# Token-routed experts, then a quantised gated feed-forward with ternary weights

A Trainium2 kernel in raw Bass, and a series of changes to it. Each change is traced through the code, then its result is given.

The kernel runs five engine programs, ordered by hand-placed semaphores. The first phase walks 19 slots of 128 tokens: PE multiplies each slot by its expert matrix twice from split fp16 operands, ACT and DVE form the activation between the two products, and SP transposes the operands by DMA. Alongside, twelve weight chunks pass through eight `STAGE` slots: ACT sums absolute values, Pool scales to integers in place, DVE clips to -1..1 into `w_tern`, and SP transposes the chunk into `WT`. `S1`, the upper four slots, first holds the expert matrices, and the four down chunks reuse the lower four slots. The second phase normalises and quantises each of the 16 token tiles and runs gate, up and down products from `WT`.

## The inputs

The reference program's inputs, by name, type and shape:

~~~text
x: float32 [4, 512, 512]
itok_BxS_13_99985: int32 [4, 512]
ctx_2048: float32 [4, 512, 512]
L0_ffn_w_gate: float32 [2048, 512]
L0_ffn_w_up: float32 [2048, 512]
L0_ffn_w_down: float32 [512, 2048]
L0_ffn_ln_weight: float32 [2048]
~~~

## The kernel

This version passes the check below. Parts that the changes do not touch are left out, as marked.

~~~python
from contextlib import ExitStack
import concourse.bass as bass
from concourse import mybir
ALU = mybir.AluOpType
ACT = mybir.ActivationFunctionType
AXX = mybir.AxisListType.X
F32 = mybir.dt.float32
F16 = mybir.dt.float16
BF16 = mybir.dt.bfloat16
I16 = mybir.dt.int16
I32 = mybir.dt.int32
ABSMAX = bass.bass_isa.ReduceOp.absmax
SUM = bass.bass_isa.ReduceOp.add
P = 128
LN_EPS = 1e-5
RMS_EPS = 1e-6
QUANT_EPS = 1e-5
QMAX = 127.0
VOCAB = 25000
XN_SCALE = 2.0**10
def routed_experts_then_quantised_ffn(
    nc: bass.Bass,
# ... lines 23 to 30 left out
):
    T, D = x.shape
    E = experts.shape[0]
    F = w_gate.shape[0]
    KC = D // P
    NT = T // P
    NX = E - 1
    NS = NX + NT
    CPP = T // P
    NC = F // D
    FK = F // P
    PER_EXPERT = VOCAB // E
    CE = 2 * KC * D
    WCH = 2048
    WN = D * F // P // WCH
    assert (T, D, E, F) == (2048, 512, 4, 2048) and experts.shape[1] == D and WN == 4
    ctx = ExitStack()
    with ctx:
        def sb(name, shape, dt):
            return ctx.enter_context(nc.sbuf_tensor(name, shape, dt))
        def sem(name):
            return ctx.enter_context(nc.semaphore(name))
        X1 = sb("X1", [P, NT * D], F32)
        CT = sb("CT", [P, E * CE], F16)
        WT = sb("WT", [P, 3 * D * F // P], BF16)
        STAGE = sb("STAGE", [P, 2 * WN * WCH], F32)
        xn = sb("xn", [P, D], F32)
        xhl = [sb(f"xhl{i}", [P, 2 * D], F16) for i in range(2)]
        xT = [sb(f"xT{i}", [P, 2 * KC, P], F16) for i in range(2)]
        g_a = sb("g_a", [P, D], F32)
        h_a = sb("h_a", [P, D], F32)
        hhl = [sb(f"hhl{i}", [P, 2 * D], F16) for i in range(2)]
        hT = [sb(f"hT{i}", [P, 2 * KC, P], F16) for i in range(2)]
        w_tern = [sb(f"w_tern{i}", [P, WCH], BF16) for i in range(2)]
        half_neg = sb("half_neg", [P, 1], F32)
        idx = sb("idx", [P, NS], I32)
        mask = sb("mask", [P, NS], F32)
        off_i = sb("off_i", [1, NS], I32)
        tau_i = sb("tau_i", [1, NX], I32)
        sc = sb("sc", [P, 8], F32)
        C_SCALE, Z_SCALE, H_SCALE, Y_SCALE, IR, IB, RR, BB = (sc[:, i:i + 1] for i in range(8))
        nsq = sb("nsq", [P, 8], F32)
        bits = sb("bits", [P, 2], I32)
        st = sb("st", [P, 2, 6], F32)
        mv = sb("mv", [P, 4, 2], F32)
        ve = sb("ve", [P, 4], F32)
        rx = sb("rx", [P, 4], F32)
        wsum = sb("wsum", [P, 3 * WN], F32)
        wtot = sb("wtot", [P, 3 * WN], F32)
        wmean = sb("wmean", [P, 3], F32)
        wscale = sb("wscale", [P, 3], F32)
        wq127 = sb("wq127", [P, 3], F32)
        up0, down0 = F * D // P, 2 * F * D // P
        Wf = WT[:, up0:3 * up0].bitcast(F32)
        down_f = WT[:, down0:down0 + 8192].bitcast(F32)
        x_extra = [down_f[:, b * D:(b + 1) * D] for b in range(NX)]
        y_extra = [down_f[:, 4096 - (b + 1) * D:4096 - b * D] for b in range(NX)]
        at = [0]
        def start(cols, dt=F32):
            n = cols if dt in (F32, I32) else (cols + 1) // 2
            a = Wf[:, at[0]:at[0] + n]
            at[0] += n
            assert at[0] <= up0 // 2
            return a if dt == F32 else a.bitcast(dt)
        ident = start(P)
        ltri = start(P, BF16)
        ones = start(P, BF16)
        iota_i = start(P, I32)
        iota_p = start(P)
        iota_h = iota_p[:, 0:NT]
        tpos_i = start(CPP, I32)
        tpos = start(CPP)
        row_i = start(NT, I32)
        row = start(NT)
        tile0_i = start(NT + 1, I32)
        tile0 = start(NT + 1)
        tok = start(CPP, I32)
        PAD = CPP // 2
        ge = start(NX * CPP, BF16).rearrange("p (b c) -> p b c", b=NX)
# ... lines 110 to 116 left out
        rank = start(CPP)
        rank_i = start(CPP, I32)
        hi_i = start(CPP, I32)
        lo_i = start(CPP, I32)
        lo_hot = start(CPP * P, F16).rearrange("p (c l) -> p c l", c=CPP)
        hi_f = start(CPP * NT).rearrange("p (c h) -> p c h", c=CPP)
# ... lines 123 to 131 left out
        xsum = start(NX * 2)
        S1 = STAGE[:, WN * WCH:]
        lnw = S1[:, 0:F]
        h = S1[:, F:2 * F]
# ... lines 136 to 138 left out
        qx = [x_rest[:, i * D:(i + 1) * D] for i in range(2)]
        qxT = [x_rest[:, (2 + i) * D:(3 + i) * D].rearrange("p (k t) -> p k t", k=KC) for i in range(2)]
        S0 = STAGE[:, 0:WN * WCH]
        hw = [S0[:, i * F:(i + 1) * F] for i in range(2)]
        qi = S0[:, 2 * F:2 * F + F // 2].bitcast(I16)
# ... lines 144 to 149 left out
        g_b = [g_a[:, :], h_a[:, :]]
        oidx = sb("oidx", [P, 2], I32)
        stb = sb("stb", [P, 2, 6], F32)
        mvb = sb("mvb", [P, 2, 2], F32)
        sx = sb("sx", [P, 2, 10], F32)
        sh = sb("sh", [P, 2, 13], F32)
        psum = ctx.enter_context(nc.psum_tensor("psum", [P, 8 * 512], F32))
# ... lines 157 to 162 left out
        NB = len(ct_ps)
        tok_in = sem("tok_in")
        ctx_in = [sem(f"ctx_in{e}") for e in range(E)]
        x_in = [sem(f"x_in{s}") for s in range(NS)]
        w_in = [sem(f"w_in{c}") for c in range(3 * WN)]
        lnw_in = sem("lnw_in")
        consts = sem("consts")
# ... lines 170 to 180 left out
        scale_ok = sem("scale_ok")
        ct_ps_ok = sem("ct_ps_ok")
        ct_hi = sem("ct_hi")
        ct_lo = sem("ct_lo")
        ln_bn = sem("ln_bn")
        ln_mv = sem("ln_mv")
        ln_ve = sem("ln_ve")
        ln_r = sem("ln_r")
        xn_ok = sem("xn_ok")
        xh_ok = sem("xh_ok")
        xl_ok = sem("xl_ok")
        xT_ok = [sem(f"xT_ok{i}") for i in range(2)]
        z_ok = sem("z_ok")
        g_ok = sem("g_ok")
        h_ok = sem("h_ok")
        hh_ok = sem("hh_ok")
        hl_ok = sem("hl_ok")
        hT_ok = [sem(f"hT_ok{i}") for i in range(2)]
        y_ok = sem("y_ok")
        added = sem("added")
        merged = sem("merged")
        w_abs = sem("w_abs")
        w_tot = sem("w_tot")
        w_mean = sem("w_mean")
        w_int = sem("w_int")
        w_q = sem("w_q")
        wT_ok = [sem(f"wT_ok{i}") for i in range(2)]
        b_bn = sem("b_bn")
        b_mv = sem("b_mv")
        b_ve = sem("b_ve")
        b_r = sem("b_r")
        b_neg = sem("b_neg")
        b_xc = sem("b_xc")
        b_max = sem("b_max")
        b_inv = sem("b_inv")
        b_f = sem("b_f")
        b_a = sem("b_a")
        b_gu = sem("b_gu")
        b_xi = sem("b_xi")
        b_q = sem("b_q")
        b_qT = [sem(f"b_qT{i}") for i in range(2)]
        gate_ok = sem("gate_ok")
        gu_ok = sem("gu_ok")
        gs_ok = sem("gs_ok")
        hb_ok = sem("hb_ok")
        sq_ok = sem("sq_ok")
        hw_ok = sem("hw_ok")
        hm_ok = sem("hm_ok")
        p_v = sem("p_v")
        p_r = sem("p_r")
        p_rk = sem("p_rk")
        v_m = sem("v_m")
        v_i = sem("v_i")
        v_f = sem("v_f")
        p_a = sem("p_a")
        p_d = sem("p_d")
        qi_ok = sem("qi_ok")
        q_ok = sem("q_ok")
        qT_ok = [sem(f"qT_ok{i}") for i in range(2)]
        d_ok = sem("d_ok")
        res_ok = sem("res_ok")
        oidx_ok = sem("oidx_ok")
        out_ok = [sem(f"out_ok{i}") for i in range(2)]
        stood_apart = sem("stood_apart")
        block = ctx.enter_context(nc.Block())
        def w_chunk(c):
            a = (c % (2 * WN)) * WCH
            return STAGE[:, a:a + WCH]
        def w_dram(c):
            w, j = divmod(c, WN)
            if w < 2:
                return (w_gate, w_up)[w][j * D:(j + 1) * D, :].rearrange("(c p) h -> p c h", p=P)
            return w_down[j * P:(j + 1) * P, :]
        def load(eng, c, parts=range(4)):
            for i in parts:
                if c < 2 * WN:
                    part = slice(i * WCH // D // 4, (i + 1) * WCH // D // 4)
                    to = w_chunk(c).rearrange("p (c h) -> p c h", h=D)[:, part, :]
                    eng.dma_start(to, w_dram(c)[:, part, :]).then_inc(w_in[c], 16)
                else:
                    part = slice(i * WCH // 4, (i + 1) * WCH // 4)
                    eng.dma_start(w_chunk(c)[:, part], w_dram(c)[:, part]).then_inc(w_in[c], 16)
        def x_rows(s):
            return x_extra[s] if s < NX else X1[:, (s - NX) * D:(s - NX + 1) * D]
        ABS = {1 + c: c for c in range(3 * WN)}
        QUANT = {5 + c if c < 3 * WN - 2 else NS - 3 * WN + c: c for c in range(3 * WN)}
        LOAD = {c - 2: c for c in range(2, 2 * WN)} | {c - WN * 2 + 7: c for c in range(2 * WN, 3 * WN)}
        EXPERT_ORDER = [1, 2, 3, 0]
        def live(u):
            return not isinstance(u, int) or 0 <= u < NT
        def past(u, n):
            return not isinstance(u, int) or u >= n
        def col(t, c, n=1):
            return t[:, c:c + n]
        def apart(eng, u):
            if not isinstance(u, int):
                eng.sem_inc(stood_apart, 1)
        @block.sync
        def _(sp):
            sp.dma_start(tok, token_ids.rearrange("(p c) -> p c", p=P)).then_inc(tok_in, 16)
            for e in EXPERT_ORDER:
                sp.dma_start(S1[:, e * KC * D:(e + 1) * KC * D].rearrange("p (j d) -> p j d", j=KC),
                             experts[e].rearrange("(j p) d -> p j d", p=P)).then_inc(ctx_in[e], 16)
            def slot_xT(s):
                sp.wait_ge(xh_ok, s + 1)
                sp.wait_ge(xl_ok, s + 1)
                if s >= 2:
                    sp.wait_ge(z_ok, s - 1)
                sp.dma_start_transpose(out=xT[s % 2][:, :, :], in_=xhl[s % 2][:, :]).then_inc(xT_ok[s % 2], 16)
            def slot_hT(s):
                sp.wait_ge(hh_ok, s + 1)
                sp.wait_ge(hl_ok, s + 1)
                if s >= 2:
                    sp.wait_ge(y_ok, s - 1)
                sp.dma_start_transpose(out=hT[s % 2][:, :, :], in_=hhl[s % 2][:, :]).then_inc(hT_ok[s % 2], 16)
            def weights_T(c):
                sp.wait_ge(w_q, c + 1)
                if c == 3 * WN - 2:
                    sp.wait_ge(merged, NX)
                sp.dma_start_transpose(
                    out=WT[:, c * WCH:(c + 1) * WCH].rearrange("p (b t) -> p b t", b=WCH // P),
                    in_=w_tern[c % 2][:, :]).then_inc(wT_ok[c % 2], 16)
            def tile_qxT(u, par):
                sp.wait_ge(b_q, u + 1)
                apart(sp, u)
                if past(u, 2):
                    sp.wait_ge(gu_ok, NC * (u - 1))
                    apart(sp, u)
                sp.dma_start_transpose(out=qxT[par], in_=qx[par]).then_inc(b_qT[par], 16)
            def tile_qT(u, par):
                sp.wait_ge(q_ok, u + 1)
                apart(sp, u)
                if past(u, 2):
                    sp.wait_ge(d_ok, u - 1)
                    apart(sp, u)
                else:
                    sp.wait_ge(y_ok, NS)
                sp.dma_start_transpose(out=qT[par], in_=qh).then_inc(qT_ok[par], 16)
            sp.wait_ge(x_in[2], 16)
            load(sp, 0)
            slot_xT(0)
            load(sp, 1)
            slot_xT(1)
            for t in range(NS + 1):
                if t + 2 < NS:
                    slot_xT(t + 2)
                if t < NS:
                    slot_hT(t)
                if t - 1 in QUANT:
                    weights_T(QUANT[t - 1])
            sp.dma_start(lnw, ln_weight.partition_broadcast(P)).then_inc(lnw_in, 16)
            tile_qxT(0, 0)
            def step(u, par):
                if live(u + 1):
                    tile_qxT(u + 1, 1 - par)
                if live(u - 1):
                    tile_qT(u - 1, 1 - par)
            for u in range(2):
                step(u, u % 2)
            with sp.Fori(2, NT - 3, 2) as u:
                step(u, 0)
                step(u + 1, 1)
            for u in range(NT - 2, NT + 1):
                step(u, u % 2)
            for i in range(2):
                sp.wait_ge(out_ok[i], 16 * NT // 2)
        @block.gpsimd
        def _(pool):
            nc.gpsimd.memset(half_neg[:, :], -0.5).then_inc(consts, 1)
            nc.gpsimd.iota(tpos_i, [[1, CPP]], base=0, channel_multiplier=CPP).then_inc(consts, 1)
            nc.gpsimd.iota(iota_i, [[1, P]], base=0, channel_multiplier=0).then_inc(consts, 1)
            nc.gpsimd.iota(row_i, [[P, NT]], base=0, channel_multiplier=1).then_inc(consts, 1)
            nc.gpsimd.iota(tile0_i, [[P, NT + 1]], base=0, channel_multiplier=0).then_inc(consts, 1)
            nc.gpsimd.memset(ones, 1.0).then_inc(consts, 1)
            nc.gpsimd.memset(ltri, 1.0).then_inc(consts, 1)
            nc.gpsimd.memset(ident, 0.0).then_inc(consts, 1)
# ... lines 357 to 361 left out
            def gather(s):
                nc.gpsimd.indirect_dma_start(x_rows(s), None, x,
                                             bass.IndirectOffsetOnAxis(ap=idx[:, s:s + 1], axis=0)
                                             ).then_inc(x_in[s], 16)
            def slot_r(s):
                pool.wait_ge(ln_ve, s + 1)
                if s >= 4:
                    pool.wait_ge(xn_ok, s - 3)
                nc.gpsimd.tensor_tensor(col(rx, s % 4), col(ve, s % 4), half_neg[:, :], ALU.pow).then_inc(ln_r, 1)
            def slot_xl(s):
                pool.wait_ge(xh_ok, s + 1)
                nc.gpsimd.tensor_tensor(xhl[s % 2][:, D:], xn[:, :], xhl[s % 2][:, 0:D], ALU.subtract).then_inc(xl_ok, 1)
# ... lines 374 to 389 left out
            for t in range(NS + 1):
                if t + 3 < NS:
                    slot_r(t + 3)
                for _ in range(2 if t < 8 else 0):
                    if gathered[0] < NS:
                        gather(gathered[0])
# ... lines 396 to 398 left out
                if t in QUANT:
                    c = QUANT[t]
                    pool.wait_ge(w_mean, c // WN + 1)
                    nc.gpsimd.tensor_scalar(w_chunk(c).bitcast(I32), w_chunk(c), col(wscale, c // WN), 0.0,
                                            ALU.mult, ALU.add).then_inc(w_int, 1)
                if t + 1 in QUANT and QUANT[t + 1] % WN == 0:
                    c = QUANT[t + 1]
                    pool.wait_ge(w_abs, c + WN)
                    nc.gpsimd.partition_all_reduce(wtot[:, c:c + WN], wsum[:, c:c + WN], P, SUM).then_inc(w_tot, 1)
            def x_scalars(u, par):
                pool.wait_ge(b_ve, u + 1)
                nc.gpsimd.tensor_tensor(sx[:, par, 1:2], sx[:, par, 0:1], half_neg[:, :], ALU.pow).then_inc(b_r, 1)
                pool.wait_ge(b_r, 2 * u + 1)
                apart(pool, u)
                nc.gpsimd.tensor_scalar(sx[:, par, 2:3], sx[:, par, 1:2], QMAX / QUANT_EPS, 0.0,
                                        ALU.mult, ALU.add).then_inc(b_r, 1)
# ... lines 415 to 425 left out
            def weigh(u, par, c):
                pool.wait_ge(hb_ok, NC * u + c + 1)
                if past(u, 2):
                    pool.wait_ge(qi_ok, u - 1)
                nc.gpsimd.tensor_tensor(hw[par][:, c * D:(c + 1) * D], h[:, c * D:(c + 1) * D],
                                        lnw[:, c * D:(c + 1) * D], ALU.mult).then_inc(hw_ok, 1)
# ... lines 432 to 468 left out
            def step(u, par):
                if live(u - 1):
                    h_scalars(u - 1, 1 - par)
                if live(u):
                    weigh(u, par, 0)
                    weigh(u, par, 1)
                if live(u - 1):
                    h_steps(u - 1, 1 - par)
                if live(u):
                    weigh(u, par, 2)
                if live(u + 2):
                    x_scalars(u + 2, par)
                if live(u + 1):
                    x_steps(u + 1, 1 - par)
                if live(u):
                    weigh(u, par, 3)
                if live(u - 3):
                    scatter(u - 3, 1 - par)
# ... lines 487 to 490 left out
                step(u + 1, 1)
            for u in range(NT - 2, NT + 3):
                step(u, u % 2)
        @block.scalar
        def _(act):
            for n, e in enumerate(EXPERT_ORDER):
                act.wait_ge(ctx_in[e], 16)
                if n:
                    act.wait_ge(nsq_ok, n)
                nc.scalar.activation(CTf[:, 0:KC * D], S1[:, e * KC * D:(e + 1) * KC * D], ACT.Square,
                                     accum_out=col(nsq, e)).then_inc(nsq_ok, 1)
            act.wait_ge(scale_ok, 1)
            act.wait_ge(nsq_ok, E)
            def slot_xh(s):
                act.wait_ge(xn_ok, s + 1)
                if s >= 2:
                    act.wait_ge(xT_ok[s % 2], 16 * (s // 2))
                nc.scalar.activation(xhl[s % 2][:, 0:D], xn[:, :], ACT.Copy).then_inc(xh_ok, 1)
            for g in range(E * KC):
                e, k = EXPERT_ORDER[g // KC], g % KC
                act.wait_ge(ct_ps_ok, g + 1)
                a = e * CE + k * D
                nc.scalar.activation(CT[:, a:a + D], ct_ps[g % NB], ACT.Copy, scale=C_SCALE).then_inc(ct_hi, 1)
                if g in (4, 5):
                    slot_xh(g - 4)
            def load_part(t, part):
                if t in LOAD:
                    if part == 0 and LOAD[t] >= 2 * WN:
                        act.wait_ge(w_q, LOAD[t] - 2 * WN + 1)
                    load(act, LOAD[t], (part,))
            for t in range(NS):
                load_part(t, 0)
                if t + 2 < NS:
                    slot_xh(t + 2)
                act.wait_ge(z_ok, t + 1)
                if t:
                    act.wait_ge(h_ok, t)
                nc.scalar.activation(g_a[:, :], z_ps[t % 2], ACT.Silu, scale=Z_SCALE).then_inc(g_ok, 1)
                load_part(t, 1)
                act.wait_ge(h_ok, t + 1)
                if t >= 2:
                    act.wait_ge(hT_ok[t % 2], 16 * (t // 2))
                nc.scalar.activation(hhl[t % 2][:, 0:D], h_a[:, :], ACT.Copy).then_inc(hh_ok, 1)
                load_part(t, 2)
                if t in ABS:
                    c = ABS[t]
                    act.wait_ge(w_in[c], 64)
                    if c:
                        act.wait_ge(w_abs, c)
                    nc.scalar.activation(w_junk, w_chunk(c), ACT.Abs, accum_out=col(wsum, c)).then_inc(w_abs, 1)
                load_part(t, 3)
            def tile_xc(u, par):
                act.wait_ge(b_neg, u + 1)
                if past(u, 1):
                    act.wait_ge(b_xi, u)
                nc.scalar.activation(xc, X1[:, bass.ds(u * D, D)], ACT.Identity, bias=sx[:, par, 5:6]).then_inc(b_xc, 1)
            def tile_xi(u, par):
                act.wait_ge(b_f, u + 1)
                if past(u, 1):
                    act.wait_ge(b_q, u)
                nc.scalar.activation(xi, xc, ACT.Copy, scale=sx[:, par, 9:10]).then_inc(b_xi, 1)
            def silu(u, par, c):
                act.wait_ge(gate_ok, NC * u + c + 1)
                if past(u, 1) or c >= 2:
                    act.wait_ge(hb_ok, NC * u + c - 1)
                nc.scalar.activation(g_b[c % 2], gate_ps[c % 2], ACT.Silu, scale=sx[:, par, 6:7]).then_inc(gs_ok, 1)
            def square(u, par, half):
                act.wait_ge(hb_ok, NC * u + 2 * (half + 1))
                if past(u, 1) or half:
                    act.wait_ge(sq_ok, 2 * u + half)
                if past(u, 2):
                    act.wait_ge(p_v, u - 1)
                nc.scalar.activation(junk, h[:, half * F // 2:(half + 1) * F // 2], ACT.Square,
                                     accum_out=sh[:, par, half:half + 1]).then_inc(sq_ok, 1)
            def tile_qi(u, par):
                act.wait_ge(v_f, u + 1)
                if past(u, 1):
                    act.wait_ge(q_ok, u)
                nc.scalar.activation(qi, hw[par], ACT.Copy, scale=sh[:, par, 12:13]).then_inc(qi_ok, 1)
# ... lines 570 to 574 left out
            act.wait_ge(y_ok, NS)
            act.wait_ge(w_q, 3 * WN)
            def step(u, par):
                if live(u - 1):
                    square(u - 1, 1 - par, 1)
                if live(u):
                    act.wait_ge(b_gu, u + 1)
                    silu(u, par, 0)
                if live(u + 1):
                    tile_xi(u + 1, 1 - par)
                if live(u):
                    silu(u, par, 1)
                if live(u - 1):
                    tile_qi(u - 1, 1 - par)
                if live(u):
                    silu(u, par, 2)
                if live(u + 2):
                    tile_xc(u + 2, par)
                if live(u):
                    silu(u, par, 3)
                    square(u, par, 0)
# ... lines 596 to 603 left out
        def _(pe):
            pe.wait_ge(consts, 10)
            pe.wait_ge(rowtot_ok, 1)
            nc.tensor.matmul(sort_ps[:, 0:4], ltri, rowtot, start=True, stop=True)
            nc.tensor.matmul(sort_ps[:, 4:8], ones, rowtot, start=True, stop=True).then_inc(cross_ok, 1)
            def transpose_group(g):
                e, k = EXPERT_ORDER[g // KC], g % KC
                if k == 0:
                    pe.wait_ge(ctx_in[e], 16)
                if g >= NB:
                    pe.wait_ge(ct_lo, g - NB + 1)
                for j in range(KC):
                    a = (e * KC + j) * D + k * P
                    last = nc.tensor.transpose(ct_ps[g % NB][:, j * P:(j + 1) * P], S1[:, a:a + P], ident)
                last.then_inc(ct_ps_ok, 1)
            for g in range(NB):
                transpose_group(g)
            pe.wait_ge(hot_ok, 1)
            for c in range(CPP):
                last = nc.tensor.matmul(inv_ps[:, 0:NT], lo_hot[:, c, :], hi_tok[:, c, :],
                                        start=(c == 0), stop=(c == CPP - 1))
            last.then_inc(inv_ok, 1)
            for g in range(NB, E * KC):
                transpose_group(g)
            pe.wait_ge(off_ok, 1)
            def product(ps, rows, off):
                n = 0
                for k in range(KC):
                    for part, cpart in ((0, 0), (0, 1), (1, 0)):
                        n += 1
                        last = nc.tensor.matmul(ps, rows[:, part * KC + k, :],
                                                CT[:, bass.ds(off + (cpart * KC + k) * D, D)],
                                                start=(n == 1), stop=(n == 3 * KC))
                return last
            def slot_z(s, par):
                off = pe.value_load(off_i[0:1, bass.ds(s, 1)], min_val=0, max_val=(E - 1) * CE)
                pe.wait_ge(xT_ok[par], 8 * (s - par) + 16)
                if past(s, 2):
                    pe.wait_ge(h_ok, s - 1)
                product(z_ps[par], xT[par], off).then_inc(z_ok, 1)
            def slot_y(s, par):
                off = pe.value_load(off_i[0:1, bass.ds(s, 1)], min_val=0, max_val=(E - 1) * CE)
                pe.wait_ge(hT_ok[par], 8 * (s - par) + 16)
                if past(s, 2):
                    pe.wait_ge(added, s - 1)
                product(y_ps[par], hT[par], off).then_inc(y_ok, 1)
            for t in range(5):
                if t <= 2:
                    pe.wait_ge(ct_lo, (2 * NB - 1, 2 * NB, E * KC)[t])
                slot_z(t, t % 2)
                if t >= 2:
                    slot_y(t - 2, t % 2)
            with pe.Fori(5, NS - 1, 2) as t:
                slot_z(t, 1)
                slot_y(t - 2, 1)
# ... lines 659 to 662 left out
            def gate_up(u, par, c):
                if c == 0:
                    pe.wait_ge(b_qT[par], 8 * (u - par) + 16)
                for w, ps, done in ((0, gate_ps, gate_ok), (1, up_ps, gu_ok)):
                    if w == 0 and (past(u, 1) or c >= 2):
                        pe.wait_ge(hb_ok, NC * u + c - 1)
                    block_w = WT[:, w * up0 + c * WCH:w * up0 + (c + 1) * WCH].rearrange(
                        "p (c k i) -> p k c i", c=WCH // D, k=KC)
                    for k in range(KC):
                        last = nc.tensor.matmul(ps[c % 2].rearrange("p (c i) -> p c i", i=P), qxT[par][:, k, :],
                                                block_w[:, k, :, :], start=(k == 0), stop=(k == KC - 1))
                    last.then_inc(done, 1)
            def down(u, par, part):
                if part == 0:
                    pe.wait_ge(qT_ok[par], 8 * (u - par) + 16)
                    if past(u, 2):
                        pe.wait_ge(res_ok, u - 1)
                rows_w = WT[:, down0:].rearrange("p (c k i) -> p k c i", c=KC, k=FK)
                for k in range(part * FK // NC, (part + 1) * FK // NC):
                    last = nc.tensor.matmul(d_ps[par].rearrange("p (c i) -> p c i", i=P), qT[par][:, k, :],
                                            rows_w[:, k, :, :], start=(k == 0), stop=(k == FK - 1))
                if part == NC - 1:
                    last.then_inc(d_ok, 1)
            def step(u, par):
                if live(u):
                    gate_up(u, par, 0)
                if live(u - 3):
                    down(u - 3, 1 - par, NC - 1)
                for c in range(1, NC):
                    if live(u):
                        gate_up(u, par, c)
                    if live(u - 2):
                        down(u - 2, par, c - 1)
            for i in range(2):
                pe.wait_ge(wT_ok[i], 16 * WN)
            pe.wait_ge(w_abs, 3 * WN)
            for u in range(2):
                step(u, u)
            for i in range(2):
                pe.wait_ge(wT_ok[i], 16 * 3 * WN // 2)
            pe.wait_ge(added, NS)
            for u in range(2, 4):
                step(u, u % 2)
            with pe.Fori(4, NT - 1, 2) as u:
                step(u, 0)
                step(u + 1, 1)
            for u in range(NT, NT + 3):
                step(u, u % 2)
        @block.vector
        def _(dve):
            done = [0]
            def link(ins):
                done[0] += 1
                ins.then_inc(chain, 1)
                dve.wait_ge(chain, done[0])
            def bc(ap, n):
                return ap.unsqueeze(2).to_broadcast([P, ap.shape[1], n])
            for s in scan:
                nc.vector.memset(s[:, :, 0:PAD], 0.0).then_inc(consts_f, 1)
            nc.vector.memset(rowtot, 0.0).then_inc(consts_f, 1)
            dve.wait_ge(consts, 8)
            for a, b in ((tpos, tpos_i), (iota_p, iota_i), (row, row_i), (tile0, tile0_i)):
                nc.vector.tensor_copy(a, b).then_inc(consts_f, 1)
            dve.wait_ge(consts_f, 7)
            dve.wait_ge(tok_in, 16)
# ... lines 728 to 787 left out
            link(nc.vector.tensor_scalar(sc[:, 1:2], sc[:, 0:1], 2.0**-80, 2.0**80, ALU.max, ALU.min))
            b_int = sc[:, 1:2].bitcast(I32)
            nc.vector.tensor_scalar(bits[:, 0:1], b_int, 24, 23, ALU.logical_shift_right, ALU.logical_shift_left).then_inc(chain, 1)
            nc.vector.tensor_scalar(bits[:, 1:2], b_int, 23, 23, ALU.logical_shift_right, ALU.logical_shift_left).then_inc(chain, 1)
# ... lines 792 to 812 left out
            def group_lo(g):
                e, k = EXPERT_ORDER[g // KC], g % KC
                a = e * CE + k * D
                dve.wait_ge(ct_hi, g + 1)
                nc.vector.scalar_tensor_tensor(CT[:, a + KC * D:a + (KC + 1) * D], ct_ps[g % NB], C_SCALE,
                                               CT[:, a:a + D], ALU.mult, ALU.subtract).then_inc(ct_lo, 1)
            def slot_stats(s):
# ... lines 820 to 832 left out
            def slot_xn(s):
                dve.wait_ge(ln_r, s + 1)
                if s:
                    dve.wait_ge(xh_ok, s)
                    dve.wait_ge(xl_ok, s)
                nc.vector.tensor_scalar(xn[:, :], x_rows(s), mv[:, s % 4, 0:1], col(rx, s % 4),
                                        ALU.subtract, ALU.mult).then_inc(xn_ok, 1)
            def slot_add(s):
                dve.wait_ge(y_ok, s + 1)
                dve.wait_ge(xn_ok, s + 1)
                if s < NX:
                    nc.vector.tensor_scalar(y_extra[s], y_ps[s % 2], col(mask, s), None, ALU.mult).then_inc(added, 1)
                else:
                    nc.vector.scalar_tensor_tensor(x_rows(s), y_ps[s % 2], col(mask, s), x_rows(s),
                                                   ALU.mult, ALU.add).then_inc(added, 1)
# ... lines 848 to 857 left out
            slot_stats(2)
            for g in range(6, E * KC):
                group_lo(g)
            link(nc.vector.tensor_tensor(t1, er, ei, ALU.subtract))
# ... lines 862 to 869 left out
            nc.vector.tensor_scalar(mask[:, 0:NX], xsum[:, 0:NX], Y_SCALE, None, ALU.mult).then_inc(mask_ok, 1)
            link(nc.vector.tensor_scalar(gt, gt, -1.0, 1.0, ALU.mult, ALU.add))
            link(nc.vector.tensor_reduce(xsum[:, NX:], gt[:, :, 1:NT], AXX, ALU.add))
            link(nc.vector.tensor_scalar(tau_i[:, :], xsum[0:1, NX:], float(D), None, ALU.mult))
            dve.wait_ge(mask_ok, 2)
            for t in range(NS + 3):
                if t + 2 < NS:
                    slot_xn(t + 2)
                if t + 3 < NS:
                    slot_stats(t + 3)
                if t < NS:
                    dve.wait_ge(g_ok, t + 1)
                    if t:
                        dve.wait_ge(hh_ok, t)
                        dve.wait_ge(hl_ok, t)
                    nc.vector.scalar_tensor_tensor(h_a[:, :], z_ps[t % 2], H_SCALE, g_a[:, :],
                                                   ALU.mult, ALU.mult).then_inc(h_ok, 1)
                if t >= 3:
                    slot_add(t - 3)
                if t < NS:
                    dve.wait_ge(hh_ok, t + 1)
                    nc.vector.tensor_tensor(hhl[t % 2][:, D:], h_a[:, :], hhl[t % 2][:, 0:D], ALU.subtract).then_inc(hl_ok, 1)
                if t - 1 in QUANT:
                    c = QUANT[t - 1]
                    dve.wait_ge(w_int, c + 1)
                    if c >= 2:
                        dve.wait_ge(wT_ok[c % 2], 16 * (c // 2))
                    nc.vector.tensor_scalar(w_tern[c % 2][:, :], w_chunk(c).bitcast(I32), 1.0, -1.0,
                                            ALU.min, ALU.max).then_inc(w_q, 1)
                if t + 1 in QUANT and QUANT[t + 1] % WN == 0:
                    w = QUANT[t + 1] // WN
                    dve.wait_ge(w_tot, w + 1)
                    link(nc.vector.tensor_reduce(col(wmean, w), wtot[:, w * WN:(w + 1) * WN], AXX, ALU.add))
                    link(nc.vector.tensor_scalar(col(wmean, w), col(wmean, w), 1.0 / (D * F), QUANT_EPS,
                                                 ALU.mult, ALU.max))
                    link(nc.vector.tensor_scalar(col(wq127, w), col(wmean, w), 1.0 / QMAX, None, ALU.mult))
                    nc.vector.reciprocal(col(wscale, w), col(wmean, w)).then_inc(w_mean, 1)
                if t == NS - 2:
                    dve.wait_ge(xn_ok, NS)
                    dve.wait_ge(added, t - 2)
                    for b in range(NX):
                        if b:
                            dve.wait_ge(merged, b)
                        tau = dve.value_load(tau_i[0:1, b:b + 1], min_val=0, max_val=(NT - 1) * D)
                        tile = X1[:, bass.ds(tau, D)]
                        nc.vector.tensor_tensor(tile, tile, y_extra[b], ALU.add).then_inc(merged, 1)
                    dve.wait_ge(merged, NX)
            def tile_stats(u, par):
                if past(u, 2):
                    dve.wait_ge(b_mv, u - 1)
                nc.vector.bn_stats(stb[:, par, :], X1[:, bass.ds(u * D, D)]).then_inc(b_bn, 1)
            def tile_mean(u, par):
                dve.wait_ge(b_bn, u + 1)
                if past(u, 2):
                    dve.wait_ge(b_xc, u - 1)
                apart(dve, u)
                nc.vector.bn_aggr(mvb[:, par, :], stb[:, par, :]).then_inc(b_mv, 1)
            def tile_var(u, par):
                dve.wait_ge(b_mv, u + 1)
                if past(u, 2):
                    dve.wait_ge(b_r, 2 * (u - 1))
                nc.vector.tensor_scalar(sx[:, par, 5:6], mvb[:, par, 0:1], -1.0, None, ALU.mult).then_inc(b_neg, 1)
                nc.vector.tensor_scalar(sx[:, par, 0:1], mvb[:, par, 1:2], LN_EPS, None, ALU.add).then_inc(b_ve, 1)
            def tile_max(u, par):
                dve.wait_ge(b_xc, u + 1)
                if past(u, 2):
                    dve.wait_ge(b_a, u - 1)
                nc.vector.tensor_reduce(sx[:, par, 4:5], xc, AXX, ALU.max, apply_absolute_value=True).then_inc(b_max, 1)
            def tile_inv(u, par):
                dve.wait_ge(b_max, u + 1)
                nc.vector.reciprocal(sx[:, par, 8:9], sx[:, par, 4:5]).then_inc(b_inv, 1)
            def tile_factor(u, par):
                dve.wait_ge(b_inv, u + 1)
                dve.wait_ge(b_r, 2 * (u + 1))
                nc.vector.tensor_scalar(sx[:, par, 9:10], sx[:, par, 8:9], QMAX, sx[:, par, 2:3],
                                        ALU.mult, ALU.min).then_inc(b_f, 1)
            def tile_qx(u, par):
                dve.wait_ge(b_xi, u + 1)
                if past(u, 2):
                    dve.wait_ge(b_qT[par], 8 * (u - par))
                nc.vector.tensor_copy(qx[par], xi).then_inc(b_q, 1)
# ... lines 951 to 958 left out
            def hidden_max(u, par, half):
                dve.wait_ge(hw_ok, NC * u + 2 * (half + 1))
                if past(u, 2):
                    dve.wait_ge(v_m, u - 1)
                nc.vector.tensor_reduce(sh[:, par, 5 + half:6 + half], hw[par][:, half * F // 2:(half + 1) * F // 2],
                                        AXX, ALU.max, apply_absolute_value=True).then_inc(hm_ok, 1)
            def hidden_both(u, par):
                s = sh[:, par, :]
                dve.wait_ge(hm_ok, 2 * (u + 1))
                if past(u, 2):
                    dve.wait_ge(p_a, 2 * (u - 1))
                nc.vector.tensor_tensor(s[:, 7:8], s[:, 5:6], s[:, 6:7], ALU.max).then_inc(v_m, 1)
            def hidden_inv(u, par):
                s = sh[:, par, :]
                dve.wait_ge(v_m, u + 1)
                nc.vector.reciprocal(s[:, 8:9], s[:, 7:8]).then_inc(v_i, 1)
            def hidden_factor(u, par):
                s = sh[:, par, :]
                dve.wait_ge(v_i, u + 1)
                dve.wait_ge(p_rk, u + 1)
                nc.vector.tensor_scalar(s[:, 12:13], s[:, 8:9], QMAX, s[:, 4:5], ALU.mult, ALU.min).then_inc(v_f, 1)
            def hidden_q(u, par):
                dve.wait_ge(qi_ok, u + 1)
                if past(u, 1):
                    dve.wait_ge(qT_ok[1 - par], 8 * (u + par))
                nc.vector.tensor_copy(qh, qi).then_inc(q_ok, 1)
            def result(u, par):
                dve.wait_ge(d_ok, u + 1)
                dve.wait_ge(p_d, u + 1)
                if past(u, 2):
                    dve.wait_ge(out_ok[par], 8 * (u - par))
                nc.vector.scalar_tensor_tensor(res[par], d_ps[par], sh[:, par, 11:12], X1[:, bass.ds(u * D, D)],
                                               ALU.mult, ALU.add).then_inc(res_ok, 1)
            dve.wait_ge(added, NS)
            dve.wait_ge(w_q, 2 * WN)
            tile_stats(0, 0)
            tile_stats(1, 1)
# ... lines 996 to 1005 left out
            tile_factor(1, 1)
            dve.wait_ge(w_q, 3 * WN)
            dve.wait_ge(y_ok, NS)
            def step(u, par):
                if live(u):
                    hidden(u, par, 0)
                if live(u + 2):
                    tile_stats(u + 2, par)
                if live(u - 1):
                    hidden_max(u - 1, 1 - par, 1)
                if live(u + 2):
                    tile_mean(u + 2, par)
                if live(u - 1):
                    hidden_both(u - 1, 1 - par)
                if live(u + 2):
                    tile_var(u + 2, par)
                if live(u - 1):
                    hidden_inv(u - 1, 1 - par)
                    hidden_factor(u - 1, 1 - par)
                if live(u):
                    hidden(u, par, 1)
                if live(u + 1):
                    tile_qx(u + 1, 1 - par)
                if live(u - 3):
                    result(u - 3, 1 - par)
                if live(u):
                    hidden(u, par, 2)
                if live(u + 2):
                    tile_max(u + 2, par)
                if live(u - 1):
                    hidden_q(u - 1, 1 - par)
                if live(u + 2):
                    tile_inv(u + 2, par)
                if live(u):
                    hidden(u, par, 3)
                    hidden_max(u, par, 0)
                if live(u + 2):
                    tile_factor(u + 2, par)
# ... lines 1044 to 1050 left out
def kernel(x, itok_BxS_13_99985, ctx_2048, L0_ffn_w_gate, L0_ffn_w_up, L0_ffn_w_down, L0_ffn_ln_weight):
# ... lines 1052 to 1066 left out
    args = [nc.dram_tensor(n, a.shape, mybir.dt.from_np(a.dtype), kind="ExternalInput").ap() for n, a in arrays.items()]
    args.append(nc.dram_tensor("out_dram", rows.shape, mybir.dt.from_np(rows.dtype), kind="ExternalOutput").ap())
# ... lines 1069 to 1072 left out
~~~

## The check

Each version is built for the chip and then run in the instruction-level simulator with its race detector on. The run must end, and the outputs must be finite and agree with the reference within bounds. A version can fail by a data race (a PSUM bank conflict among them), a semaphore race, a deadlock, NaN or inf, wrong values, a read of memory that it has not written, or a refusal by the build. The simulator fills memory that was never written with NaN and refuses most reads of bytes that still belong to an earlier tile.

## Change 1, to the kernel above

~~~diff
--- before.py
+++ after.py
@@ -251,15 +251,6 @@
             if w < 2:
                 return (w_gate, w_up)[w][j * D:(j + 1) * D, :].rearrange("(c p) h -> p c h", p=P)
             return w_down[j * P:(j + 1) * P, :]
-        def load(eng, c, parts=range(4)):
-            for i in parts:
-                if c < 2 * WN:
-                    part = slice(i * WCH // D // 4, (i + 1) * WCH // D // 4)
-                    to = w_chunk(c).rearrange("p (c h) -> p c h", h=D)[:, part, :]
-                    eng.dma_start(to, w_dram(c)[:, part, :]).then_inc(w_in[c], 16)
-                else:
-                    part = slice(i * WCH // 4, (i + 1) * WCH // 4)
-                    eng.dma_start(w_chunk(c)[:, part], w_dram(c)[:, part]).then_inc(w_in[c], 16)
         def x_rows(s):
             return x_extra[s] if s < NX else X1[:, (s - NX) * D:(s - NX + 1) * D]
         ABS = {1 + c: c for c in range(3 * WN)}
@@ -281,6 +272,15 @@
             for e in EXPERT_ORDER:
                 sp.dma_start(S1[:, e * KC * D:(e + 1) * KC * D].rearrange("p (j d) -> p j d", j=KC),
                              experts[e].rearrange("(j p) d -> p j d", p=P)).then_inc(ctx_in[e], 16)
+            def load(c, halves=(0, 1)):
+                for i in halves:
+                    if c < 2 * WN:
+                        part = slice(i * WCH // D // 2, (i + 1) * WCH // D // 2)
+                        to = w_chunk(c).rearrange("p (c h) -> p c h", h=D)[:, part, :]
+                        sp.dma_start(to, w_dram(c)[:, part, :]).then_inc(w_in[c], 16)
+                    else:
+                        part = slice(i * WCH // 2, (i + 1) * WCH // 2)
+                        sp.dma_start(w_chunk(c)[:, part], w_dram(c)[:, part]).then_inc(w_in[c], 16)
             def slot_xT(s):
                 sp.wait_ge(xh_ok, s + 1)
                 sp.wait_ge(xl_ok, s + 1)
@@ -317,17 +317,27 @@
                     sp.wait_ge(y_ok, NS)
                 sp.dma_start_transpose(out=qT[par], in_=qh).then_inc(qT_ok[par], 16)
             sp.wait_ge(x_in[2], 16)
-            load(sp, 0)
+            load(0)
             slot_xT(0)
-            load(sp, 1)
+            load(1)
             slot_xT(1)
             for t in range(NS + 1):
+                if t in LOAD:
+                    c = LOAD[t]
+                    if c == WN:
+                        sp.wait_ge(ct_ps_ok, E * KC)
+                    if c < 2 * WN:
+                        load(c, (0,))
                 if t + 2 < NS:
                     slot_xT(t + 2)
+                if t in LOAD and LOAD[t] < 2 * WN:
+                    load(LOAD[t], (1,))
                 if t < NS:
                     slot_hT(t)
                 if t - 1 in QUANT:
                     weights_T(QUANT[t - 1])
+                if t in LOAD and LOAD[t] >= 2 * WN:
+                    load(LOAD[t])
             sp.dma_start(lnw, ln_weight.partition_broadcast(P)).then_inc(lnw_in, 16)
             tile_qxT(0, 0)
             def step(u, par):
@@ -513,32 +523,23 @@
                 nc.scalar.activation(CT[:, a:a + D], ct_ps[g % NB], ACT.Copy, scale=C_SCALE).then_inc(ct_hi, 1)
                 if g in (4, 5):
                     slot_xh(g - 4)
-            def load_part(t, part):
-                if t in LOAD:
-                    if part == 0 and LOAD[t] >= 2 * WN:
-                        act.wait_ge(w_q, LOAD[t] - 2 * WN + 1)
-                    load(act, LOAD[t], (part,))
             for t in range(NS):
-                load_part(t, 0)
                 if t + 2 < NS:
                     slot_xh(t + 2)
                 act.wait_ge(z_ok, t + 1)
                 if t:
                     act.wait_ge(h_ok, t)
                 nc.scalar.activation(g_a[:, :], z_ps[t % 2], ACT.Silu, scale=Z_SCALE).then_inc(g_ok, 1)
-                load_part(t, 1)
                 act.wait_ge(h_ok, t + 1)
                 if t >= 2:
                     act.wait_ge(hT_ok[t % 2], 16 * (t // 2))
                 nc.scalar.activation(hhl[t % 2][:, 0:D], h_a[:, :], ACT.Copy).then_inc(hh_ok, 1)
-                load_part(t, 2)
                 if t in ABS:
                     c = ABS[t]
-                    act.wait_ge(w_in[c], 64)
+                    act.wait_ge(w_in[c], 32)
                     if c:
                         act.wait_ge(w_abs, c)
                     nc.scalar.activation(w_junk, w_chunk(c), ACT.Abs, accum_out=col(wsum, c)).then_inc(w_abs, 1)
-                load_part(t, 3)
             def tile_xc(u, par):
                 act.wait_ge(b_neg, u + 1)
                 if past(u, 1):
~~~

The change moves the weight-chunk loads that ACT issued in quarters onto SP in halves, lowers ACT's wait on `w_in[c]` to 32, and replaces ACT's `w_q` wait by SP's program order. Two things are to be checked: whether `ct_ps_ok` at `E * KC` covers every reader of `S1` before chunk `WN` lands, and whether `weights_T` makes SP wait for `w_q` of each slot's old chunk before a down load.

`S1` is slots 4 to 7 of `STAGE`. Chunk 4 is loaded at t = 2 behind `sp.wait_ge(ct_ps_ok, E * KC)`, and chunks 5 to 7 follow in SP's program order. PE adds one to `ct_ps_ok` on the last transpose of each of 16 groups, and the Trainium skill's page "TensorE: Matmul & The Clock Gate" has matmuls complete in program order. ACT's `Square` passes read `S1` too. A group fills one of the `NB` banks in `ct_ps`, and PSUM has only eight, so group 15 waits for `ct_lo`, DVE adds that after `ct_hi`, and ACT adds `ct_hi` only past `act.wait_ge(nsq_ok, E)`. Sixteen covers both readers.

Down chunk 8 + j reuses slot j at t = 7 + j, behind `weights_T(QUANT[t - 1])`, which is chunk 1 + j and waits for `w_q` at 2 + j. DVE adds to `w_q` in chunk order after `w_int`. Pool's in-place pass follows `w_mean`, which follows `w_abs` at 4. Old chunk j has no reader left. Each chunk then receives two DMAs of 16, exactly the 32 that ACT awaits.

Verdict: it passes the check.

Result: the version passed the check.

## Change 2, to the kernel above

~~~diff
--- before.py
+++ after.py
@@ -531,10 +531,9 @@
                 if t >= 2:
                     act.wait_ge(hT_ok[t % 2], 16 * (t // 2))
                 nc.scalar.activation(hhl[t % 2][:, 0:D], h_a[:, :], ACT.Copy).then_inc(hh_ok, 1)
-                load_part(t, 2)
                 if t in ABS:
                     c = ABS[t]
-                    act.wait_ge(w_in[c], 64)
+                    act.wait_ge(w_in[c], 32)
                     if c:
                         act.wait_ge(w_abs, c)
                     nc.scalar.activation(w_junk, w_chunk(c), ACT.Abs, accum_out=col(wsum, c)).then_inc(w_abs, 1)
~~~

The change deletes the call `load_part(t, 2)` on ACT and lowers ACT's wait on `w_in[c]` from 64 to 32. Two things are to be checked: whether every quarter of each chunk's `STAGE` slot is still loaded by some call of `load`, and whether `w_in[c]` at 32 proves that all the DMAs issued into `w_chunk(c)` have landed before the `ACT.Abs` pass reads it.

`load` issues one DMA of 16 for each entry of `parts`. Chunks 0 and 1 come from SP with all four quarters. Chunks 2 to 11 come from ACT through `load_part(t, 0)`, `load_part(t, 1)` and `load_part(t, 3)`: three DMAs, 48 in all. Quarter 2, columns 1024 to 1535 of the slot, gets no weights, although the `ACT.Abs` pass reads all 2048 columns.

Chunk 2 has its three DMAs issued at t = 0, and `act.wait_ge(w_in[c], 32)` for it runs at t = 3. Quarters 0 and 1 add up to 32, and so do quarters 1 and 3. The Trainium skill's page "DMA: Bandwidth & Descriptors" says that completion is not FIFO per issuing engine and that a count short of the full one does not tell which bytes have landed.

The wait on `w_in[2]` can therefore pass while quarter 0 is still being written, and the pass then reads it. The missing quarter is a second fault, but chunk 2's wait stands before the pass that would read it, so the ambiguous count is met first.

Verdict: it fails with a semaphore race.

Result: the version failed with a semaphore race.

~~~text
SemaphoreRace: Activation (I-1007) waits for semaphore $126 w_in2 >= 32, which can be met by Activation (I-957) (incremented it to 16), Activation (I-963) (incremented it to 32) and also by Activation (I-963) (incremented it to 32), Activation (I-966) (incremented it to 48): on hardware the wait may pass after either.
~~~

## Change 3, on top of change 1

~~~diff
--- before.py
+++ after.py
@@ -61,7 +61,7 @@
         h_a = sb("h_a", [P, D], F32)
         hhl = [sb(f"hhl{i}", [P, 2 * D], F16) for i in range(2)]
         hT = [sb(f"hT{i}", [P, 2 * KC, P], F16) for i in range(2)]
-        w_tern = [sb(f"w_tern{i}", [P, WCH], BF16) for i in range(2)]
+        w_tern = sb("w_tern", [P, WCH], BF16)
         half_neg = sb("half_neg", [P, 1], F32)
         idx = sb("idx", [P, NS], I32)
         mask = sb("mask", [P, NS], F32)
@@ -204,7 +204,7 @@
         w_mean = sem("w_mean")
         w_int = sem("w_int")
         w_q = sem("w_q")
-        wT_ok = [sem(f"wT_ok{i}") for i in range(2)]
+        wT_ok = sem("wT_ok")
         b_bn = sem("b_bn")
         b_mv = sem("b_mv")
         b_ve = sem("b_ve")
@@ -255,7 +255,7 @@
             return x_extra[s] if s < NX else X1[:, (s - NX) * D:(s - NX + 1) * D]
         ABS = {1 + c: c for c in range(3 * WN)}
         QUANT = {5 + c if c < 3 * WN - 2 else NS - 3 * WN + c: c for c in range(3 * WN)}
-        LOAD = {c - 2: c for c in range(2, 2 * WN)} | {c - WN * 2 + 7: c for c in range(2 * WN, 3 * WN)}
+        LOAD = {c - 2: c for c in range(2, 2 * WN)} | {c - WN * 2 + 6: c for c in range(2 * WN, 3 * WN)}
         EXPERT_ORDER = [1, 2, 3, 0]
         def live(u):
             return not isinstance(u, int) or 0 <= u < NT
@@ -299,7 +299,7 @@
                     sp.wait_ge(merged, NX)
                 sp.dma_start_transpose(
                     out=WT[:, c * WCH:(c + 1) * WCH].rearrange("p (b t) -> p b t", b=WCH // P),
-                    in_=w_tern[c % 2][:, :]).then_inc(wT_ok[c % 2], 16)
+                    in_=w_tern[:, :]).then_inc(wT_ok, 16)
             def tile_qxT(u, par):
                 sp.wait_ge(b_q, u + 1)
                 apart(sp, u)
@@ -694,13 +694,11 @@
                         gate_up(u, par, c)
                     if live(u - 2):
                         down(u - 2, par, c - 1)
-            for i in range(2):
-                pe.wait_ge(wT_ok[i], 16 * WN)
+            pe.wait_ge(wT_ok, 16 * 2 * WN)
             pe.wait_ge(w_abs, 3 * WN)
             for u in range(2):
                 step(u, u)
-            for i in range(2):
-                pe.wait_ge(wT_ok[i], 16 * 3 * WN // 2)
+            pe.wait_ge(wT_ok, 16 * 3 * WN)
             pe.wait_ge(added, NS)
             for u in range(2, 4):
                 step(u, u % 2)
@@ -893,9 +891,9 @@
                 if t - 1 in QUANT:
                     c = QUANT[t - 1]
                     dve.wait_ge(w_int, c + 1)
-                    if c >= 2:
-                        dve.wait_ge(wT_ok[c % 2], 16 * (c // 2))
-                    nc.vector.tensor_scalar(w_tern[c % 2][:, :], w_chunk(c).bitcast(I32), 1.0, -1.0,
+                    if c:
+                        dve.wait_ge(wT_ok, 16 * c)
+                    nc.vector.tensor_scalar(w_tern[:, :], w_chunk(c).bitcast(I32), 1.0, -1.0,
                                             ALU.min, ALU.max).then_inc(w_q, 1)
                 if t + 1 in QUANT and QUANT[t + 1] % WN == 0:
                     w = QUANT[t + 1] // WN
~~~

The change makes `w_tern` one buffer and `wT_ok` one semaphore, rewrites the waits on it, and moves the down-chunk loads one iteration earlier. Two things are to be checked: whether DVE's wait for `wT_ok` at `16 * c` proves the previous transpose has finished with `w_tern` and can always be met, and whether SP has seen `w_q` for each `STAGE` slot's old chunk before the earlier load overwrites it.

SP's transpose of chunk c waits for `w_q` at c + 1, which DVE adds by writing that chunk into `w_tern`. When DVE stands at `dve.wait_ge(wT_ok, 16 * c)`, only transposes 0 to c - 1 can have been issued, and `16 * c` is all they can add. Passing proves that every one has ended. The count is reachable: transpose c - 1 stands in an earlier SP iteration, whose operand waits DVE has already served, and needs `w_q` at c, already given, and transpose 10 also needs `merged` at 3, which DVE adds at t = 17, before chunk 11 at t = 19. PE's count of 128 is equally exact, because transpose 8 cannot be issued until DVE has seen 128. Its later count, 192, is the total of twelve.

Down chunk 8 + j now enters slot j at t = 6 + j, behind `weights_T(QUANT[t - 1])`, which is chunk j and waits for `w_q` at j + 1. That increment is DVE's read of old chunk j. It follows `w_int` at j + 1, and Pool's pass follows `w_mean` and `w_abs` at 4, so DVE, Pool and ACT have all left the slot.

Verdict: it passes the check.

Result: the version passed the check.

## Change 4, on top of change 1

~~~diff
--- before.py
+++ after.py
@@ -251,11 +251,20 @@
             if w < 2:
                 return (w_gate, w_up)[w][j * D:(j + 1) * D, :].rearrange("(c p) h -> p c h", p=P)
             return w_down[j * P:(j + 1) * P, :]
+        def load(eng, c, parts=range(4)):
+            for i in parts:
+                if c < 2 * WN:
+                    part = slice(i * WCH // D // 4, (i + 1) * WCH // D // 4)
+                    to = w_chunk(c).rearrange("p (c h) -> p c h", h=D)[:, part, :]
+                    eng.dma_start(to, w_dram(c)[:, part, :]).then_inc(w_in[c], 16)
+                else:
+                    part = slice(i * WCH // 4, (i + 1) * WCH // 4)
+                    eng.dma_start(w_chunk(c)[:, part], w_dram(c)[:, part]).then_inc(w_in[c], 16)
         def x_rows(s):
             return x_extra[s] if s < NX else X1[:, (s - NX) * D:(s - NX + 1) * D]
         ABS = {1 + c: c for c in range(3 * WN)}
         QUANT = {5 + c if c < 3 * WN - 2 else NS - 3 * WN + c: c for c in range(3 * WN)}
-        LOAD = {c - 2: c for c in range(2, 2 * WN)} | {c - WN * 2 + 7: c for c in range(2 * WN, 3 * WN)}
+        LOAD = {c - 2: c for c in range(2, 2 * WN)} | {c - WN * 2 + 6: c for c in range(2 * WN, 3 * WN)}
         EXPERT_ORDER = [1, 2, 3, 0]
         def live(u):
             return not isinstance(u, int) or 0 <= u < NT
~~~

The change adds an outer `load(eng, c, parts)` that issues quarters, beside SP's own `load(c, halves)`, and moves the down chunks' `LOAD` keys one iteration earlier. Two things are to be checked: whether each call on SP resolves to the two-half `load` that matches ACT's wait for 32 on `w_in[c]`, and whether `w_q` for each `STAGE` slot's old chunk is awaited before the earlier load overwrites it.

`def load(c, halves=(0, 1))` stands in the body of SP's function, ahead of every call there, so `load` is a local name in that body. `load(0)`, `load(1)`, `load(c, (0,))`, `load(LOAD[t], (1,))` and `load(LOAD[t])` all bind to it and not to the outer `load(eng, c, parts=range(4))`. Each chunk gets two DMAs of 16, blocks 0:2 and 2:4 of four, or columns 0:1024 and 1024:2048 for a down chunk. That makes 32, with the whole slot covered, and ACT waits for exactly 32.

`LOAD` has keys 0 to 5 for chunks 2 to 7 and now 6 to 9 for chunks 8 to 11, with no key used twice. Down chunk 8 + j enters slot j at t = 6 + j, after `weights_T(QUANT[t - 1])`. `QUANT[5 + j]` is j, so SP has waited for `w_q` at j + 1. DVE adds that by reading old chunk j, after `w_int` at j + 1 from Pool's in-place pass, which itself follows `w_mean` and ACT's `w_abs` at 4. All readers of the slot are finished.

Verdict: it passes the check.

Result: the version passed the check.

## Change 5, on top of change 3

~~~diff
--- before.py
+++ after.py
@@ -61,7 +61,7 @@
         h_a = sb("h_a", [P, D], F32)
         hhl = [sb(f"hhl{i}", [P, 2 * D], F16) for i in range(2)]
         hT = [sb(f"hT{i}", [P, 2 * KC, P], F16) for i in range(2)]
-        w_tern = sb("w_tern", [P, WCH], BF16)
+        w_tern = [sb(f"w_tern{i}", [P, WCH], BF16) for i in range(2)]
         half_neg = sb("half_neg", [P, 1], F32)
         idx = sb("idx", [P, NS], I32)
         mask = sb("mask", [P, NS], F32)
@@ -299,7 +299,7 @@
                     sp.wait_ge(merged, NX)
                 sp.dma_start_transpose(
                     out=WT[:, c * WCH:(c + 1) * WCH].rearrange("p (b t) -> p b t", b=WCH // P),
-                    in_=w_tern[:, :]).then_inc(wT_ok, 16)
+                    in_=w_tern[c % 2][:, :]).then_inc(wT_ok, 16)
             def tile_qxT(u, par):
                 sp.wait_ge(b_q, u + 1)
                 apart(sp, u)
@@ -891,9 +891,9 @@
                 if t - 1 in QUANT:
                     c = QUANT[t - 1]
                     dve.wait_ge(w_int, c + 1)
-                    if c:
-                        dve.wait_ge(wT_ok, 16 * c)
-                    nc.vector.tensor_scalar(w_tern[:, :], w_chunk(c).bitcast(I32), 1.0, -1.0,
+                    if c >= 2:
+                        dve.wait_ge(wT_ok, 16 * (c - 1))
+                    nc.vector.tensor_scalar(w_tern[c % 2][:, :], w_chunk(c).bitcast(I32), 1.0, -1.0,
                                             ALU.min, ALU.max).then_inc(w_q, 1)
                 if t + 1 in QUANT and QUANT[t + 1] % WN == 0:
                     w = QUANT[t + 1] // WN
~~~

The change splits `w_tern` into two alternating buffers again, keeps the single `wT_ok`, and relaxes DVE's wait to `16 * (c - 1)`. Two things are to be checked: whether that count proves transpose `c - 2` has finished reading `w_tern[c % 2]` while transpose `c - 1` may add to `wT_ok`, and whether PE's wait for `16 * 2 * WN` proves that all gate and up chunks of `WT` have landed.

DVE writes chunks 0 and 1 into `w_tern[0]` and `w_tern[1]` without waiting for `wT_ok`, since `if c >= 2:` skips both. SP issues transpose 0 after `w_q` at 1 and transpose 1 after `w_q` at 2, and neither waits for the other. Both can be in flight, and each adds 16 to the one `wT_ok`, when DVE comes to chunk 2 and waits for 16.

Transpose 1 alone supplies 16, and so does a mixture, such as both increments from half of the engines. The Trainium skill's page "DMA: Bandwidth & Descriptors" describes this case: two DMAs in flight on one semaphore, where the later one's early completions fill the count. The wait can pass while transpose 0 still reads `w_tern[0]`, and DVE overwrites it with chunk 2. A chip is exposed as well.

PE's `pe.wait_ge(wT_ok, 16 * 2 * WN)` comes only after the 19 slots. Chunk 2 is quantised at t = 8, so DVE's wait is met first.

Verdict: it fails with a semaphore race.

Result: the version failed with a semaphore race.

~~~text
SemaphoreRace: DVE (I-3326) waits for semaphore $177 wT_ok >= 16, which can be met by SP (I-136) (incremented it to 16) and also by SP (I-148) (incremented it to 32): on hardware the wait may pass after either.
~~~
